# Start-up reordering: biases and the first sequence's query loads moved to the ScalarE queue, early function load, earlier constants and xT loads, TensorE warm-up matmuls

A Trainium2 kernel in raw Bass, reviewed for correctness before it was run.

## The reference

~~~python
import numpy as np
import jax
import jax.numpy as jnp
def _softmax(x, axis=-1):
    return jax.nn.softmax(x, axis=axis)
def _gelu(x):
    return jax.nn.gelu(x, approximate=True)
def _silu(x):
    return jax.nn.silu(x)
def _sigmoid(x):
    return jax.nn.sigmoid(x)
def _layernorm(x, axis=-1, eps=1e-05):
    m = jnp.mean(x, axis=axis, keepdims=True)
    v = jnp.var(x, axis=axis, keepdims=True)
    return (x - m) / jnp.sqrt(v + eps)
def _scatter_add(tgt, idx, src, axis=0):
    return tgt.at[idx].add(src)
def _segment_sum(src, seg, n):
    return jax.ops.segment_sum(src, seg, n)
kernel_name = 'mk_seq_postln_d1_jaxref_r8_889007'
def setup_inputs(seed: int=0):
    np.random.seed(seed)
    _w = jnp.asarray
    def _L0_attn_setup():
        import jax, jax.numpy as jnp
        import numpy as np
        D_MODEL = 128
        N_HEADS = 16
        LAMBDA = 0.5
        EPS = 1e-09
        key = jax.random.key(seed)
        ks = jax.random.split(key, 5)
        B, L, D = (2, 256, D_MODEL)
        scale = 1.0 / np.sqrt(D)
        return {'x': jax.random.normal(ks[0], (B, L, D), dtype=jnp.float32), 'Wq': jax.random.normal(ks[1], (D, D), dtype=jnp.float32) * scale, 'bq': jnp.zeros((D,), dtype=jnp.float32), 'Wk': jax.random.normal(ks[2], (D, D), dtype=jnp.float32) * scale, 'bk': jnp.zeros((D,), dtype=jnp.float32), 'Wv': jax.random.normal(ks[3], (D, D), dtype=jnp.float32) * scale, 'bv': jnp.zeros((D,), dtype=jnp.float32), 'Wo': jax.random.normal(ks[4], (D, D), dtype=jnp.float32) * scale, 'bo': jnp.zeros((D,), dtype=jnp.float32)}
    _L0_attn_in = _L0_attn_setup()
    def _L0_ffn_setup():
        import jax, jax.numpy as jnp
        import numpy as np
        JITTER_EPS = 0.01
        def phi_routing(logits, jitter_eps=JITTER_EPS):
            m, sel = jax.lax.top_k(logits, 2)
            T, E = logits.shape
            m1 = m[:, :1]
            factor1 = jnp.maximum(jnp.abs(logits), m1)
            mask1 = (m1 - logits) / factor1 > 2.0 * jitter_eps
            p1 = jax.nn.softmax(jnp.where(mask1, -jnp.inf, logits), axis=-1)
            mult1 = jnp.take_along_axis(p1, sel[:, :1], axis=-1)
            m2 = m[:, 1:2]
            factor2 = jnp.maximum(jnp.abs(logits), m2)
            mask2 = (m2 - logits) / factor2 > 2.0 * jitter_eps
            drop_top1 = jnp.arange(E)[None, :] == sel[:, :1]
            p2 = jax.nn.softmax(jnp.where(mask2 | drop_top1, -jnp.inf, logits), axis=-1)
            mult2 = jnp.take_along_axis(p2, sel[:, 1:2], axis=-1)
            return (jnp.concatenate([mult1, mult2], axis=-1), sel)
        key = jax.random.key(seed)
        k = jax.random.split(key, 5)
        B, S, H, F, E = (1, 64, 128, 512, 8)
        return {'hidden_states': jax.random.normal(k[0], (B, S, H), jnp.float32), 'gate_w': jax.random.normal(k[1], (E, H), jnp.float32) * 0.02, 'w1': jax.random.normal(k[2], (E, F, H), jnp.float32) * 0.02, 'w2': jax.random.normal(k[3], (E, H, F), jnp.float32) * 0.02, 'w3': jax.random.normal(k[4], (E, F, H), jnp.float32) * 0.02}
    _L0_ffn_in = _L0_ffn_setup()
    _d = {'L0_attn_x': _L0_attn_in['x'], 'L0_attn_Wq': _L0_attn_in['Wq'], 'L0_attn_bq': _L0_attn_in['bq'], 'L0_attn_Wk': _L0_attn_in['Wk'], 'L0_attn_bk': _L0_attn_in['bk'], 'L0_attn_Wv': _L0_attn_in['Wv'], 'L0_attn_bv': _L0_attn_in['bv'], 'L0_attn_Wo': _L0_attn_in['Wo'], 'L0_attn_bo': _L0_attn_in['bo'], 'L0_ffn_gate_w': _L0_ffn_in['gate_w'], 'L0_ffn_w1': _L0_ffn_in['w1'], 'L0_ffn_w2': _L0_ffn_in['w2'], 'L0_ffn_w3': _L0_ffn_in['w3']}
    _x0 = _d['L0_attn_x']
    _d['L0_attn_x'] = jax.random.normal(jax.random.fold_in(jax.random.key(seed), 1), (16, 512, 128), dtype=_x0.dtype)
    del _x0
    return _d
def reference(L0_attn_x, L0_attn_Wq, L0_attn_bq, L0_attn_Wk, L0_attn_bk, L0_attn_Wv, L0_attn_bv, L0_attn_Wo, L0_attn_bo, L0_ffn_gate_w, L0_ffn_w1, L0_ffn_w2, L0_ffn_w3):
    def _L0_attn_ref(x, Wq, bq, Wk, bk, Wv, bv, Wo, bo):
        import jax, jax.numpy as jnp
        import numpy as np
        D_MODEL = 128
        N_HEADS = 16
        LAMBDA = 0.5
        EPS = 1e-09
        B, L, D = x.shape
        H = N_HEADS
        dk = D // H
        def heads(y):
            return y.reshape(B, L, H, dk).transpose(0, 2, 1, 3)
        Q = heads(x @ Wq.T + bq)
        K = heads(x @ Wk.T + bk)
        V = heads(x @ Wv.T + bv)
        scores = jnp.einsum('bhqd,bhkd->bhqk', Q, K) / jnp.sqrt(jnp.float32(dk))
        probs = jax.nn.softmax(scores, axis=-1)
        intervened = probs.at[:, :, :, 0].set(0.0)
        denom = jnp.clip(intervened.sum(axis=-1, keepdims=True), 1e-09, None)
        intervened = intervened / denom
        combined = probs + LAMBDA * (intervened - probs)
        attn_out = jnp.einsum('bhqk,bhkd->bhqd', combined, V)
        attn_out = attn_out.transpose(0, 2, 1, 3).reshape(B, L, D)
        return attn_out @ Wo.T + bo
    def _L0_ffn_ref(hidden_states, gate_w, w1, w2, w3):
        import jax, jax.numpy as jnp
        import numpy as np
        JITTER_EPS = 0.01
        def phi_routing(logits, jitter_eps=JITTER_EPS):
            m, sel = jax.lax.top_k(logits, 2)
            T, E = logits.shape
            m1 = m[:, :1]
            factor1 = jnp.maximum(jnp.abs(logits), m1)
            mask1 = (m1 - logits) / factor1 > 2.0 * jitter_eps
            p1 = jax.nn.softmax(jnp.where(mask1, -jnp.inf, logits), axis=-1)
            mult1 = jnp.take_along_axis(p1, sel[:, :1], axis=-1)
            m2 = m[:, 1:2]
            factor2 = jnp.maximum(jnp.abs(logits), m2)
            mask2 = (m2 - logits) / factor2 > 2.0 * jitter_eps
            drop_top1 = jnp.arange(E)[None, :] == sel[:, :1]
            p2 = jax.nn.softmax(jnp.where(mask2 | drop_top1, -jnp.inf, logits), axis=-1)
            mult2 = jnp.take_along_axis(p2, sel[:, 1:2], axis=-1)
            return (jnp.concatenate([mult1, mult2], axis=-1), sel)
        B, S, H = hidden_states.shape
        E = w1.shape[0]
        x = hidden_states.reshape(-1, H)
        logits = x @ gate_w.T
        routing_weights, selected = phi_routing(logits)
        T = x.shape[0]
        wte = jnp.zeros((T, E), x.dtype).at[jnp.arange(T)[:, None], selected].add(routing_weights)
        out = jnp.zeros_like(x)
        for e in range(E):
            h = jax.nn.silu(x @ w1[e].T) * (x @ w3[e].T)
            out = out + wte[:, e:e + 1] * (h @ w2[e].T)
        return out.reshape(B, S, H)
    x = L0_attn_x
    x = _layernorm(x + _L0_attn_ref(x, L0_attn_Wq, L0_attn_bq, L0_attn_Wk, L0_attn_bk, L0_attn_Wv, L0_attn_bv, L0_attn_Wo, L0_attn_bo), axis=-1)
    x = _layernorm(x + _L0_ffn_ref(x, L0_ffn_gate_w, L0_ffn_w1, L0_ffn_w2, L0_ffn_w3), axis=-1)
    return x
_drawn_inputs = setup_inputs
def setup_inputs(seed=0):
    import zlib
    import numpy as np
    out = dict(_drawn_inputs(seed))
    spreads = {'L0_attn_bq': (0.0, 0.756),
     'L0_attn_bk': (0.0, 0.8),
     'L0_attn_bv': (0.0, 0.1),
     'L0_attn_bo': (0.0, 0.1)}
    factors = {'L0_ffn_gate_w': 3.968, 'L0_ffn_w1': 3.481, 'L0_ffn_w2': 3.463, 'L0_ffn_w3': 3.464}
    for name, (base, spread) in spreads.items():
        noise = np.random.default_rng([zlib.crc32(name.encode()), seed]).standard_normal(out[name].shape)
        drawn = base * np.exp(spread * noise) if base else spread * noise
        out[name] = jnp.asarray(drawn.astype(out[name].dtype))
    for name, factor in factors.items():
        out[name] = (out[name] * factor).astype(out[name].dtype)
    return out
~~~

## The kernel before

This version passed the check below.

Parts that the change does not touch are left out, as marked.

~~~python
from contextlib import ExitStack
import numpy as np
import concourse.bass as bass
from concourse import mybir
P = 128
NB, L, D = 16, 512, 128
NH = 16
DK = D // NH
NT = NB * L
QC = L // P
HG = 4
NG = NH // HG
VW = 32
PARTS = 3
KR = PARTS * PARTS * DK
MR = 2
E, F = 8, 512
FC = F // P
HALVES = 2
TK = HALVES * P
REGION = NT + TK
FULL = 2 * NT // TK - (E - 1)
TILES = FULL + (2 * NT - FULL * TK) // P + E - 1
ROUTED = NB - 3
FIRST = 2 * ROUTED * L // TK - (E - 1)
ROW = 132
SKIP = 1 << 20
IDLE = 24
EPS = 1e-5
JITTER2 = 0.02
SCALE = float(1.0 / np.sqrt(np.float32(DK)))
BIG = 3.0e38
def layer(nc, xT, x, wqT, wkT, wvT, woT, bq, bk, bv, bo, gateT, w1T, w3T, w2T, out):
    f32, bf16, i32 = mybir.dt.float32, mybir.dt.bfloat16, mybir.dt.int32
    ALU, ACT, AXX = mybir.AluOpType, mybir.ActivationFunctionType, mybir.AxisListType.X
    parts_d = nc.dram_tensor("parts_d", [2, 2, PARTS, DK, NH * L], bf16).ap()
    y_d = nc.dram_tensor("y_d", [2 * NT, D], f32).ap()
    rows_d = nc.dram_tensor("rows_d", [E * REGION + E * TK, ROW], f32).ap()
# ... lines 39 to 42 left out
    with ctx:
        def sb(name, shape, dt=f32):
            return ctx.enter_context(nc.sbuf_tensor(name + "_sb", shape, dt))
        def sem(name):
            return ctx.enter_context(nc.semaphore(name))
        regions = [sb(f"region{n}", [P, E * F]) for n in range(4)]
        QS = [regions[n][:, :].bitcast(bf16).rearrange("p (h q) -> p h q", h=NH) for n in (0, 1)]
        KS = [regions[n][:, :].bitcast(bf16).rearrange("p (h q) -> p h q", h=NH) for n in (2, 3)]
        W1, W3, W2 = regions[0], regions[2], regions[1]
        pt_flat = [sb(f"probs{n}", [P, HG * QC * L]) for n in range(2)]
        PT = [t[:, :].rearrange("p (j c q) -> p j c q", j=HG, c=QC) for t in pt_flat]
# ... lines 54 to 59 left out
        xgate = [sb(f"x_gate{n}", [P, QC, E]) for n in range(3)]
        pregate = sb("pregate", [P, QC, E])
        bq_sb, bk_sb = sb("bq", [D, 1]), sb("bk", [D, 1])
        bv_sb, bo_sb = sb("bv", [P, D]), sb("bo", [P, D])
        gate_sb = sb("gate", [D, E])
        ident = sb("ident", [P, P])
        upper = sb("upper", [P, P])
        ones = sb("ones", [P, P])
        full = [sb(f"full_{n}", [P, L]) for n in "qk"]
        qk_parts = [sb(f"{n}_parts", [P, PARTS, L], bf16) for n in "qk"]
        VE = [sb(f"values{n}", [P, QC, NH, VW]) for n in range(2)]
        notkey0 = sb("notkey0", [P, 1])
        rowmax = [sb(f"rowmax{n}", [P, HG * QC]) for n in range(2)]
        negmax = [sb(f"negmax{n}", [HG * QC, P]) for n in range(2)]
        negmax_parts = [sb(f"negmax_parts{n}", [HG * QC, MR, P], bf16) for n in range(2)]
        TN = sb("TN", [P, NG, L // VW, VW])
        recips = sb("recips", [P, 2, NG * QC * HG])
        T1, T2 = (sb(n, [P, NG, L // VW, DK]) for n in ("T1", "T2"))
        attn = sb("attn", [P, L // VW, NG, DK])
        attnT = sb("attnT", [D, L])
        attn_out = sb("attn_out", [P, QC, D + E])
        ysum = sb("ysum", [P, QC, D])
        stats = sb("stats", [P, QC, 6])
        meanvar = sb("meanvar", [P, QC, 2])
        minushalf, rstd = (sb(n, [P, QC]) for n in ("minushalf", "rstd"))
        xn = sb("xn", [P, QC, D])
        LL = sb("logits", [P, 2, QC, E])
# ... lines 87 to 91 left out
        H = sb("H", [P, 2, QC, E])
# ... lines 93 to 104 left out
        XE = [sb(f"sent{n}", [P, QC, 2, ROW]) for n in range(2)]
# ... lines 106 to 117 left out
        def psum(name, banks):
            return ctx.enter_context(nc.psum_tensor(name, [P, banks, L], f32))
# ... lines 120 to 124 left out
        RING, YRING = 6, 3
        values_flat = VE[0][:, :, :, :].rearrange("p c h v -> p (c h v)")
        XG = [values_flat[:, n * HALVES * ROW:(n + 1) * HALVES * ROW].rearrange("p (w r) -> p w r", w=HALVES)
              for n in range(RING)]
        parts_flat = [t[:, :, :].rearrange("p t q -> p (t q)").bitcast(f32) for t in qk_parts]
        XGT = [parts_flat[1][:, n * TK:(n + 1) * TK] for n in range(2)]
        at = 0
        SG = [carve(0, at + n * FC * TK, FC * TK).rearrange("p (c q) -> p c q", c=FC) for n in range(2)]
        at += 2 * FC * TK
        HH = [carve(0, at + n * FC * TK, FC * TK).rearrange("p (c q) -> p c q", c=FC) for n in range(2)]
        at += 2 * FC * TK
        YO = [carve(0, at + n * TK, TK).rearrange("p (w d) -> p w d", w=HALVES) for n in range(YRING)]
        W1T, W3T = ([t[:, :] for t in ts] for ts in (xT_sb, full))
        up_ps, lin_ps = (mx_ps[n][:, :, :].rearrange("p k (c q) -> p (k c) q", q=TK) for n in range(2))
        xgt_ps, y_ps = ring_ps[0][:, 0, :], ring_ps[1][:, 0, :]
        def tile_by_expert(first, last):
            words = (last - first) * E
            return [parts_flat[0][0:1, n * words:(n + 1) * words].rearrange("p (t e) -> p t e", e=E) for n in range(2)]
        FRING, RRING = 6, 4
        def carve3(n):
            return carve(1, n * L, L).rearrange("p (c d) -> p c d", c=QC)
        Y0, Y1 = ([carve3(FRING * k + n) for n in range(FRING)] for k in range(2))
        RES = [carve3(2 * FRING + n) for n in range(RRING)]
        sum_ps = [mx_ps[n // 2][:, n % 2, :] for n in range(4)]
        s_weights_qk, s_weights_qk_last = sem("weights_qk"), 16 * 4
        s_weights, s_weights_last = sem("weights"), 16 * 8
        s_const, s_woh = sem("constants"), sem("halved_wo")
        s_pre, s_logits, s_mags = sem("gate_sum_step"), sem("logits_done"), sem("magnitudes_done")
        s_ones, s_const_dve = sem("rows_of_ones"), sem("constants_dve")
        s_pool_const = sem("pool_constant")
        s_xT, s_x = [sem(f"xT_loaded{n}") for n in range(2)], sem("x_loaded")
        s_split, s_split_step = sem("qk_split"), sem("qk_split_step")
        s_k0_split, s_k0_step = sem("first_k_split"), sem("first_k_split_step")
        s_parts_stored = [sem(f"{n}_parts_stored") for n in "qk"]
        s_qk_loaded, UNIT_LOADS = [sem(f"qk_loaded{n}") for n in range(2 * NG)], 16 * 2 * PARTS
        s_v_step = sem("values_without_key0")
        s_mx_ready, s_mx_done = sem("mx_ready"), sem("mx_done")
        s_m_split, s_m_split_step = sem("m_split"), sem("m_split_step")
        s_m_loaded = [sem(f"m_loaded{n}") for n in range(2)]
        s_ring_ready, s_ring_done = sem("ring_ready"), sem("ring_done")
        s_pv_ready, s_acc_drained = sem("pv_ready"), sem("acc_drained")
        s_norm, s_at = sem("norm_step"), sem("attn_transposed")
# ... lines 167 to 185 left out
        UNITS, STEPS = NB * NG, 2 * QC
        PERIODS = range(-3 * NG, NB * NG)
# ... lines 188 to 191 left out
        BEHIND = {(0, 5): ("px", -2), (1, 3): ("v0", 1), (1, 4): ("v1", 1), (2, 2): ("wo0", -1), (2, 3): ("wo1", -1),
                  (3, 1): ("q", 3), (3, 5): ("k", 3)}
        ONCE = {(-2 * NG, 0): ("gc", 0), (-2 * NG + 1, 0): ("gw", 0)}
        ROUTE = {(0, 1): 0, (0, 2): 1, (0, 3): 2, (0, 4): 3, (1, 1): 4, (1, 6): 5}
# ... lines 196 to 213 left out
        TAIL_RING = {(1, 1): ("px", NB - 2), (4, 0): ("wo0", NB - 1), (4, 1): ("wo1", NB - 1),
                     (15, 1): ("px", NB - 1)}
        TAIL = ring_count
# ... lines 217 to 219 left out
        def bank_of(n):
            return ring_ps[n % 3 if n < TAIL else 2][:, 0, :]
        def qk_loaded(u):
            return s_qk_loaded[u % (2 * NG)], UNIT_LOADS * (u // (2 * NG) + 1)
        def split_no(b, which):
# ... lines 225 to 233 left out
        def is_tile(t):
            return 0 <= t < TILES
        SPARE, SENT = 16, 16 * 2 * QC
        NORM, LN, RT, SENT_STEPS, OFFS = 6, 2 * QC, 20, 4, QC + 1
        block = ctx.enter_context(nc.Block())
        @block.sync
        def _(sp):
            def load_xT(b):
                if is_seq(b - 2):
                    sp.wait_ge(s_ring_ready, ring_at["v1", b - 2] + 1)
                sp.dma_start(xT_sb[b % 2][:, :], xT[:, b * L:(b + 1) * L]).then_inc(s_xT[b % 2], 16)
            load_xT(0)
            for dst, src in ((wq_sb, wqT), (wk_sb, wkT), (bq_sb, bq), (bk_sb, bk)):
                sp.dma_start(dst[:, :], src).then_inc(s_weights_qk, 16)
            for dst, src in ((wvg_sb[:, 0:D], wvT), (gate_sb[:, :], gateT)):
                sp.dma_start(dst, src).then_inc(s_weights, 16)
            for j in range(HG):
                sp.dma_start(wo_sb[VW * j:VW * (j + 1), :],
                             woT.rearrange("(g j d) n -> j g d n", j=HG, d=DK)[j]).then_inc(s_weights, 16)
            sp.dma_start(bv_sb[:, :], bv.to_broadcast([P, D])).then_inc(s_weights, 16)
            sp.dma_start(bo_sb[:, :], bo.to_broadcast([P, D])).then_inc(s_weights, 16)
            def load_x(b):
                if is_seq(b - 1):
                    sp.wait_ge(s_ysum, b)
                sp.dma_start(x_sb[:, :, :], x_b[b]).then_inc(s_x, 16)
            def store_parts(b, which):
                sp.wait_ge(*split_done(b, which))
                if is_seq(b - 2):
                    for g in range(NG):
                        sp.wait_ge(*qk_loaded(NG * (b - 2) + g))
                sp.dma_start(parts_d[b % 2, which].rearrange("t d (h q) -> (d h) t q", q=L),
                             qk_parts[which][:, :, :]).then_inc(s_parts_stored[which], 16)
            def load_qk(u):
                b, g = divmod(u, NG)
                if g == 0:
                    sp.wait_ge(s_parts_stored[0], 16 * (b + 1))
                    sp.wait_ge(s_parts_stored[1], 16 * (b + 1))
                if is_unit(u - 2 * NG):
                    sp.wait_ge(s_ring_ready, ring_at["st", u - 2 * NG, 15] + 1)
                else:
                    sp.wait_ge(s_ones, b % 2 + 1)
                heads = slice(HG * g * L, HG * (g + 1) * L)
                stored_q, stored_k = (parts_d[b % 2, which][:, :, heads] for which in range(2))
                s_loaded = qk_loaded(u)[0]
                for a in range(PARTS):
                    rows = slice(PARTS * DK * a, PARTS * DK * (a + 1))
                    sp.dma_start(QS[b % 2][rows, HG * g:HG * (g + 1), :],
                                 stored_q[a].unsqueeze(1).to_broadcast([DK, PARTS, HG * L])).then_inc(s_loaded, 16)
                    sp.dma_start(KS[b % 2][rows, HG * g:HG * (g + 1), :],
                                 stored_k.rearrange("t d q -> d t q")).then_inc(s_loaded, 16)
            def move_negmax(u):
                b, g = divmod(u, NG)
                sp.wait_ge(s_m_split, u + 1)
                for t in range(MR):
                    sp.dma_start(QS[b % 2][KR + t:KR + t + 1, HG * g:HG * (g + 1), :]
                                 .rearrange("o h (c q) -> o (h c) q", c=QC),
                                 negmax_parts[u % 2][:, t, :]).then_inc(s_m_loaded[u % 2], 16)
            def load_weights(u, s_loaded, *weights):
                sp.wait_ge(s_ring_ready, ring_at["st", u, 15] + 1)
                words = slice(E * F // NG * (u % NG), E * F // NG * (u % NG + 1))
                for dst, src in weights:
                    sp.dma_start(dst[:, words], src[:, words]).then_inc(s_loaded, 16)
            for p in PERIODS:
                b, g = divmod(p, NG)
                if is_unit(p + 1):
                    move_negmax(p + 1)
                if g == 0 and is_seq(b - 1):
                    load_x(b - 1)
                if g == 1 and is_seq(b + 2):
                    store_parts(b + 2, 0)
                if g == 2:
                    if is_seq(b + 2):
                        store_parts(b + 2, 1)
                    if 0 < b + 3 < NB:
                        load_xT(b + 3)
                if is_unit(p + 6):
                    load_qk(p + 6)
                if UNITS - 2 * NG < p <= UNITS - NG:
                    load_weights(p - 1, s_w13, (W1, w1T), (W3, w3T))
                elif p > UNITS - NG:
                    load_weights(p - 1, s_w2, (W2, w2T))
            def pad_ends():
                sp.wait_ge(s_ends, 1)
                for e in range(E):
                    end = sp.value_load(end_i[0:1, e:e + 1], min_val=0, max_val=E * REGION - TK)
                    sp.dma_start(rows_d[bass.ds(end, TK), :].rearrange("(w p) r -> p w r", w=HALVES),
                                 padrow[:, :].unsqueeze(1).to_broadcast([P, HALVES, ROW])).then_inc(s_pad, 16)
            load_x(NB - 1)
            sp.wait_ge(s_scattered, SPARE + SENT * ROUTED)
# ... lines 323 to 341 left out
            def final_load(b):
                if b >= FRING:
                    sp.wait_ge(s_f_sum, b - FRING + 1)
                for s, rows in enumerate((Y0, Y1)):
                    sp.dma_start(rows[b % FRING], y_f[s, b]).then_inc(s_f_in[b % FRING], 16)
            def final_store(b):
                sp.wait_ge(s_f_norm, b + 1)
# ... lines 349 to 359 left out
        def _(pe):
            def ring_bank(*what):
                n = ring_at[what]
                if n >= 3:
                    pe.wait_ge(s_ring_done, n - 2 if n < TAIL else n)
                return bank_of(n)
            def maxima(u, k):
# ... lines 367 to 370 left out
                if k == 0:
                    pe.wait_ge(*qk_loaded(u))
                h = HG * g + k // 2
                for i in range(2):
# ... lines 375 to 378 left out
            def scores(u, i):
# ... lines 380 to 384 left out
                nc.tensor.matmul(bank, KS[b % 2][0:KR + MR, h, P * c:P * (c + 1)],
                                 QS[b % 2][0:KR + MR, h, :], start=True, stop=True).then_inc(s_ring_ready, 1)
            def values(u, c):
                b, g = divmod(u, NG)
# ... lines 389 to 403 left out
            def behind(name, b):
# ... lines 405 to 410 left out
                elif name == "gc":
                    pe.wait_ge(s_weights, s_weights_last)
                    pe.wait_ge(s_const, 1)
                    pe.wait_ge(s_woh, 1)
                    nc.tensor.matmul(bank[:, 0:E], centre[:, :], gate_sb[:, :], start=True, stop=True)
# ... lines 416 to 437 left out
                    nc.tensor.matmul(bank[:, 0:QC * E], upper[:, :], Hs[:, :, :], start=True, stop=True)
                    last = nc.tensor.matmul(bank[:, QC * E:2 * QC * E], ones[:, :], Hs[:, :, :],
                                            start=True, stop=True)
                last.then_inc(s_ring_ready, 1)
            pe.wait_ge(s_weights_qk, s_weights_qk_last)
            for p in PERIODS:
                b, g = divmod(p, NG)
                for k in range(STEPS):
                    if is_unit(p):
                        scores(p, 2 * k)
                    if is_unit(p + 2):
                        maxima(p + 2, k)
                    if is_unit(p):
                        scores(p, 2 * k + 1)
                    if is_unit(p - 1) and k % 2 == 1:
                        values(p - 1, k // 2)
                    if k == 1 and is_unit(p + 1):
                        negmax_to_rows(p + 1)
                    if (p, k) in ONCE:
                        behind(*ONCE[p, k])
                    if (g, k) in BEHIND:
                        name, off = BEHIND[g, k]
                        if is_seq(b + off):
                            behind(name, b + off)
            def tile_in(t):
# ... lines 463 to 522 left out
            for n in range(IDLE):
                nc.tensor.matmul(acc_ps[:, 0, :], KS[1][:, 0, 0:P], KS[1][:, 0, :], start=True, stop=True)
            for b in range(NB):
                pe.wait_ge(s_f_in[b % FRING], 16 * 2 * (b // FRING + 1))
                if b >= 4:
                    pe.wait_ge(s_f_norm, b - 3)
                for n, part in enumerate((Y0, Y1)):
                    last = nc.tensor.matmul(sum_ps[b % 4], ident[:, :], part[b % FRING].rearrange("p c d -> p (c d)"),
                                            start=(n == 0), stop=(n == 1))
                last.then_inc(s_f_sum, 1)
        @block.scalar
        def _(act):
            act.wait_ge(s_weights_qk, s_weights_qk_last)
            def ring_bank(*what):
                act.wait_ge(s_ring_ready, ring_at[what] + 1)
                return bank_of(ring_at[what])
            def exp_chunk(u, i):
                if i == 0 and u >= 2:
                    act.wait_ge(s_pv_ready, u - 1)
                nc.scalar.activation(PT[u % 2][:, i // QC, i % QC, :], ring_bank("st", u, i),
                                     ACT.Exp, scale=SCALE).then_inc(s_ring_done, 1)
            def negmax_rows(u):
                if u >= 2:
                    act.wait_ge(s_m_split, u - 1)
                nc.scalar.activation(negmax[u % 2][:, :], ring_bank("mT", u)[0:HG * QC, 0:P], ACT.Copy)\
                  .then_inc(s_ring_done, 1)
            def behind(name, b):
                if name == "gc":
                    act.wait_ge(s_weights, s_weights_last)
                    nc.scalar.activation(wog_sb[:, 0:D], wo_sb[:, :], ACT.Copy, scale=0.5).then_inc(s_woh, 1)
                bank = ring_bank(name, b)
                if name in ("q", "k"):
                    which = int(name == "k")
                    if b > 0:
                        act.wait_ge(*split_done(b - 1, which))
                    done = nc.scalar.activation(full[which][:, :], bank, ACT.Identity, bias=(bq_sb, bk_sb)[which][:, 0:1])
                elif name == "gc":
# ... lines 560 to 564 left out
                elif name in ("v0", "v1"):
                    chunks = slice(QC // 2 * int(name[1:]), QC // 2 * (int(name[1:]) + 1))
                    if b == 0:
                        act.wait_ge(s_const_dve, 10)
                    if b >= 2:
                        act.wait_ge(s_pv_ready, NG * (b - 1))
                    if b >= 3:
                        act.wait_ge(s_pre, 2 * (b - 2))
                    rows = bank[:, 0:QC // 2 * (D + E)].rearrange("p (c d) -> p c d", c=QC // 2)
                    nc.scalar.activation(xgate[b % 3][:, chunks, :], rows[:, :, D:D + E], ACT.Copy)
                    done = nc.scalar.activation(VE[b % 2][:, chunks, :, DK:2 * DK],
                                                rows[:, :, 0:D].rearrange("p c (h d) -> p c h d", h=NH), ACT.Copy)
                elif name in ("wo0", "wo1"):
                    chunks = slice(QC // 2 * int(name[2:]), QC // 2 * (int(name[2:]) + 1))
                    if b > 0:
                        act.wait_ge(s_ysum, b)
                        act.wait_ge(s_pre, 2 * b)
                    done = nc.scalar.activation(attn_out[:, chunks, :], bank[:, 0:QC // 2 * (D + E)]
                                                .rearrange("p (c d) -> p c d", c=QC // 2), ACT.Copy)
                elif name == "px":
                    done = nc.scalar.activation(prefix[:, :, :, :], bank[:, 0:2 * QC * E]
                                                .rearrange("p (s c e) -> p s c e", s=2, c=QC), ACT.Copy)
                done.then_inc(s_ring_done, 1)
            def magnitudes(b):
                act.wait_ge(s_logits, b + 1)
                if b > 0:
                    act.wait_ge(s_rt, RT * b)
                nc.scalar.activation(mags[:, :, :], LL[:, 0, :, :], ACT.Abs).then_inc(s_mags, 1)
            def routing_exp(b):
                act.wait_ge(s_rt, RT * b + 8)
                nc.scalar.activation(expd[:, :, :, :], dist[:, :, :, :], ACT.Exp, scale=-1.0).then_inc(s_expd, 1)
            for p in PERIODS:
                b, g = divmod(p, NG)
                for k in range(STEPS):
                    if is_unit(p):
                        exp_chunk(p, 2 * k)
                        exp_chunk(p, 2 * k + 1)
                    if k == 1 and is_unit(p + 1):
                        negmax_rows(p + 1)
                    if (p, k) in ONCE:
                        behind(*ONCE[p, k])
                    if (g, k) in BEHIND:
                        name, off = BEHIND[g, k]
                        if is_seq(b + off):
                            behind(name, b + off)
                    if (g, k) == (3, 6) and is_seq(b - 1):
                        magnitudes(b - 1)
                    if (g, k) == (0, 4) and is_seq(b - 2):
                        routing_exp(b - 2)
            def copy_weights(t):
                if t >= 2:
                    act.wait_ge(s_lin, t - 1)
                if t == FIRST:
                    act.wait_ge(s_tab_done, 3)
                expert = act.value_load(woff_i[0:1, t:t + 1], min_val=0, max_val=(E - 1) * F)
                for to, held in ((W1T, W1), (W3T, W3)):
                    nc.scalar.activation(to[t % 2], held[:, bass.ds(expert, F)], ACT.Copy, scale=2.0)\
                      .then_inc(s_w_copied, 1)
            def tile_in(t):
                act.wait_ge(s_xgt_ready, t + 1)
                n = P * halves(t)
                nc.scalar.activation(XGT[t % 2][:, 0:n], xgt_ps[:, TK * (t % 2):TK * (t % 2) + n], ACT.Copy)\
                  .then_inc(s_xgt, 1)
            act.wait_ge(s_tab_done, 1)
            act.wait_ge(s_w13, 16 * 2 * NG)
            act.wait_ge(*split_done(NB - 1, 1))
            copy_weights(0)
            act.wait_ge(s_parts_stored[1], 16 * NB)
            tile_in(0)
            for t in range(TILES):
                if is_tile(t + 1):
                    copy_weights(t + 1)
                act.wait_ge(s_up, t + 1)
                if t == 0:
                    act.wait_ge(s_pv_ready, UNITS - 1)
                n = P * halves(t)
                nc.scalar.activation(SG[t % 2][:, :, 0:n], up_ps[:, :, 0:n], ACT.Silu).then_inc(s_silu, 1)
# ... lines 642 to 650 left out
            for b in range(NB):
                act.wait_ge(s_f_rstd, 3 * (b + 1))
                if b >= RRING:
                    act.wait_ge(s_f_stored[b % RRING], 16 * (b // RRING))
                for c in range(QC):
                    last = nc.scalar.activation(RES[b % RRING][:, c, :], sum_ps[b % 4][:, P * c:P * (c + 1)], ACT.Identity,
                                                scale=f_rstd[:, b % 2, c:c + 1], bias=f_shift[:, b % 2, c:c + 1])
                last.then_inc(s_f_norm, 1)
        @block.vector
        def _(dve):
            V = nc.vector
            step_of = [0]
            def cst(ins):
                step_of[0] += 1
                ins.then_inc(s_const_dve, 1)
                dve.wait_ge(s_const_dve, step_of[0])
            two_ones = float(np.array([0x3F803F80], np.uint32).view(np.float32)[0])
            V.memset(regions[2][64:P, :], two_ones).then_inc(s_ones, 1)
            dve.wait_ge(s_ring_done, ring_at["k", 0] + 1)
            exact, parts = full[1], qk_parts[1]
            V.tensor_copy(parts[:, 0, :], exact[:, :]).then_inc(s_k0_step, 1)
            dve.wait_ge(s_k0_step, 1)
            V.tensor_tensor(exact[:, :], exact[:, :], parts[:, 0, :], ALU.subtract).then_inc(s_k0_step, 1)
            dve.wait_ge(s_k0_step, 2)
            V.tensor_copy(parts[:, 1, :], exact[:, :]).then_inc(s_k0_step, 1)
            dve.wait_ge(s_k0_step, 3)
            V.tensor_tensor(parts[:, 2, :], exact[:, :], parts[:, 1, :], ALU.subtract).then_inc(s_k0_split, 1)
            V.memset(regions[3][64:P, :], two_ones).then_inc(s_ones, 1)
            dve.wait_ge(s_const, 1)
            for n in range(2):
                cst(V.memset(XE[n][:, :, :, :], 0.0))
                cst(V.memset(VE[n][:, :, :, :], 0.0))
                cst(V.memset(VE[n][:, :, :, 2 * DK], 1.0))
                cst(V.memset(VE[n][:, :, :, 2 * DK + 1], 1.0))
                cst(V.tensor_scalar(VE[n][:, 0, :, 2 * DK + 1], VE[n][:, 0, :, 2 * DK + 1], notkey0[:, 0:1],
                                    None, ALU.mult))
            def maxima(u, k):
                n = STEPS * u + k
                if k == 0 and u >= 2:
                    dve.wait_ge(s_ring_ready, ring_at["mT", u - 2] + 1)
                dve.wait_ge(s_mx_ready, n + 1)
                V.tensor_reduce(rowmax[u % 2][:, 2 * k:2 * k + 2], mx_ps[n % 2][:, :, :], axis=AXX, op=ALU.max,
                                negate=True).then_inc(s_mx_done, 1)
            def sums_by_query(u):
                b, g = divmod(u, NG)
                if g == 0 and b > 0:
                    dve.wait_ge(s_norm, NORM * b)
                dve.wait_ge(s_pv_ready, u + 1)
                V.transpose(TN[:, g, :, :].rearrange("p c v -> p (c v)"), acc_ps[:, 0, :]).then_inc(s_acc_drained, 1)
            SUMS = TN[:, :, :, :].rearrange("p g c v -> p (g c) v")
            z, z2 = SUMS[:, :, 2 * DK], SUMS[:, :, 2 * DK + 1]
# ... lines 702 to 736 left out
            def route(rb, part):
# ... lines 738 to 740 left out
                def best(s, step):
                    V.tensor_reduce(top[:, s, :], LL[:, s, :, :], axis=AXX, op=ALU.max).then_inc(s_rt, 1)
                    rt(step + 1)
                    V.scalar_tensor_tensor(out=dist[:, s, :, :], in0=LL[:, s, :, :], scalar=-1.0,
                                           in1=per_chunk(top[:, s, :]), op0=ALU.mult, op1=ALU.add).then_inc(s_rt, 1)
                def first_of_best(s, step):
                    rt(step)
                    V.scalar_tensor_tensor(out=absl[:, :, :], in0=dist[:, s, :, :], scalar=0.0, in1=rev[:, :, :],
                                           op0=ALU.is_equal, op1=ALU.mult).then_inc(s_rt, 1)
                    rt(step + 1)
                    V.tensor_reduce(rank[:, :], absl[:, :, :], axis=AXX, op=ALU.max).then_inc(s_rt, 1)
# ... lines 752 to 755 left out
                elif part == 1:
# ... lines 757 to 759 left out
                    V.scalar_tensor_tensor(out=L2, in0=H1, scalar=-BIG, in1=L1,
                                           op0=ALU.mult, op1=ALU.add).then_inc(s_rt, 1)
                    rt(6)
                    best(1, 6)
# ... lines 764 to 769 left out
                elif part == 3:
                    dve.wait_ge(s_mags, rb + 1)
                    V.tensor_tensor(factor[:, :, :, :], per_choice(mags[:, :, :]),
                                    top[:, :, :].unsqueeze(3).to_broadcast([P, 2, QC, E]), ALU.max).then_inc(s_rt, 1)
                    rt(13)
                    V.scalar_tensor_tensor(out=kept[:, :, :, :], in0=factor[:, :, :, :], scalar=JITTER2,
                                           in1=dist[:, :, :, :], op0=ALU.mult, op1=ALU.is_ge).then_inc(s_rt, 1)
                elif part == 4:
                    rt(14)
# ... lines 779 to 802 left out
            tile_no, expert, row0, woff = (tab[:, n, :] for n in range(4))
            def whole_tiles(n, rows):
                tb(V.tensor_copy(tabi[:, :], n))
                tb(V.tensor_scalar(tabi[:, :], tabi[:, :], rows.bit_length() - 1, None, ALU.logical_shift_right))
# ... lines 807 to 814 left out
            def tile_places(first, last):
# ... lines 816 to 827 left out
                tb(V.tensor_reduce(no, gn, axis=AXX, op=ALU.add))
            def tile_rows(first, last, rows):
                which = slice(first, last)
                no = tab[:, 4, 0:last - first]
# ... lines 832 to 844 left out
            def first_tables():
                dve.wait_ge(s_parts_stored[0], 16 * NB)
                dve.wait_ge(s_offs, OFFS * ROUTED + 1)
                tb(V.memset(padded[:, :, :], 0.0))
# ... lines 849 to 969 left out
        def _(pool):
            G = nc.gpsimd
            step_of = [0]
            def cst(ins):
                step_of[0] += 1
                ins.then_inc(s_pool_const, 1)
                pool.wait_ge(s_pool_const, step_of[0])
            cst(G.memset(ones[:, :], 1.0))
            cst(G.affine_select(out=ident[:, :], in_=ones[:, :], compare_op=ALU.is_equal, fill=0.0, base=0,
# ... lines 979 to 996 left out
            cst(G.memset(padrow[:, D:D + 1].bitcast(i32), SKIP))
            G.memset(rank[:, :], 0.0).then_inc(s_const, 1)
            def split_negmax(u):
                pool.wait_ge(s_ring_done, ring_at["mT", u] + 1)
# ... lines 1001 to 1006 left out
            def split_qk(b, which):
# ... lines 1008 to 1010 left out
                if b > 0:
                    pool.wait_ge(s_parts_stored[which], 16 * b)
                G.tensor_copy(parts[:, 0, :], exact[:, :]).then_inc(s_split_step, 1)
                pool.wait_ge(s_split_step, 3 * n + 1)
# ... lines 1015 to 1019 left out
            def values_without_key0(b):
# ... lines 1021 to 1024 left out
                G.tensor_tensor(VEb[:, :, :, 0:DK], VEb[:, :, :, DK:2 * DK],
                                bv_sb[:, :].rearrange("p (h d) -> p h d", h=NH).unsqueeze(1)
                                           .to_broadcast([P, QC, NH, DK]), ALU.add).then_inc(s_v_step, 1)
                pool.wait_ge(s_v_step, 3 * b + 1)
                G.tensor_scalar(VEb[:, 0, :, DK:2 * DK], VEb[:, 0, :, 0:DK], notkey0[:, 0:1], None,
                                ALU.mult).then_inc(s_v_step, 1)
                G.tensor_copy(VEb[:, 1:QC, :, DK:2 * DK], VEb[:, 1:QC, :, 0:DK]).then_inc(s_v_step, 1)
            def normalise(b):
                SUMS = TN[:, :, :, :].rearrange("p g c v -> p (g c) v")
# ... lines 1034 to 1037 left out
                pool.wait_ge(s_norm, NORM * b + 3)
                G.tensor_tensor(by_head(T1), SUMS[:, :, 0:DK], per_head(0), ALU.mult).then_inc(s_norm, 1)
                G.tensor_tensor(by_head(T2), SUMS[:, :, DK:2 * DK], per_head(1), ALU.mult).then_inc(s_norm, 1)
                pool.wait_ge(s_norm, NORM * b + 5)
                if b > 0:
# ... lines 1043 to 1045 left out
            def add_bo(b):
# ... lines 1047 to 1049 left out
                G.tensor_tensor(x_sb[:, :, :], x_sb[:, :, :],
                                bo_sb[:, :].unsqueeze(1).to_broadcast([P, QC, D]), ALU.add).then_inc(s_xb, 1)
            def residual(b):
                pool.wait_ge(s_ring_done, ring_at["wo1", b] + 1)
# ... lines 1054 to 1061 left out
            def inverse_deviation(b):
                pool.wait_ge(s_ln, LN * (b + 1))
                if b > 0:
                    pool.wait_ge(s_xn, b)
                G.tensor_scalar(rstd[:, :], meanvar[:, :, 1], EPS, None, ALU.add).then_inc(s_rstd, 1)
                pool.wait_ge(s_rstd, 2 * b + 1)
                pool.wait_ge(s_pre, 2 * b + 1)
                G.tensor_tensor(pregate[:, :, :], pregate[:, :, :],
                                bog_sb[:, :].unsqueeze(1).to_broadcast([P, QC, E]), ALU.add).then_inc(s_pre, 1)
                G.tensor_tensor(rstd[:, :], rstd[:, :], minushalf[:, :], ALU.pow).then_inc(s_rstd, 1)
                pool.wait_ge(s_rstd, 2 * b + 2)
# ... lines 1073 to 1076 left out
                G.tensor_tensor(LL[:, 0, :, :], pregate[:, :, :],
                                rstd[:, :].unsqueeze(2).to_broadcast([P, QC, E]), ALU.mult).then_inc(s_logits, 1)
            def send_x(b):
                pool.wait_ge(s_xn, b + 1)
                if b >= 2:
                    pool.wait_ge(s_scattered, SPARE + SENT * (b - 1))
                for s in range(2):
                    G.tensor_scalar(XE[b % 2][:, :, s, 0:D], xn[:, :, :], 0.5, None, ALU.mult).then_inc(s_sent_step, 1)
                G.tensor_copy(XE[b % 2][:, :, :, D].bitcast(i32).rearrange("p c s -> p s c"), dest[:, :, :])\
                 .then_inc(s_sent_step, 1)
                pool.wait_ge(s_sent_step, SENT_STEPS * b + 3)
                G.tensor_scalar(dest[:, :, :], dest[:, :, :], float(L), None, ALU.add).then_inc(s_sent_step, 1)
            def count_rows(b):
                pool.wait_ge(s_ring_done, ring_at["px", b] + 1)
# ... lines 1091 to 1094 left out
                if b > 0:
                    pool.wait_ge(s_offs, OFFS * b)
                G.tensor_copy(offs[:, 0, :], offs[:, QC, :] if b > 0 else eoff[:, :]).then_inc(s_offs, 1)
                for c in range(QC):
                    pool.wait_ge(s_offs, OFFS * b + 1 + c)
                    G.tensor_tensor(offs[:, c + 1, :], offs[:, c, :], prefix[:, 1, c, :], ALU.add).then_inc(s_offs, 1)
            def scatter(b, s, chunks=range(QC)):
                pool.wait_ge(s_rt, RT * (b + 1))
                pool.wait_ge(s_sent_step, SENT_STEPS * (b + 1))
                for c in chunks:
                    G.indirect_dma_start(rows_d, bass.IndirectOffsetOnAxis(ap=pos[b % 2][:, s, c:c + 1], axis=0),
                                         XE[b % 2][:, c, s, :], None).then_inc(s_scattered, 16)
            r = E * REGION
            G.dma_start(rows_d[r:r + E * TK, :].rearrange("(e p) w -> p e w", p=P),
# ... lines 1109 to 1181 left out
_SHAPES = {
# ... lines 1183 to 1186 left out
def kernel(**inputs):
# ... lines 1188 to 1206 left out
    args = [nc.dram_tensor(k, list(_SHAPES[k]), mybir.dt.float32, kind="ExternalInput").ap() for k in _SHAPES]
    out = nc.dram_tensor("out", [NT, D], mybir.dt.float32, kind="ExternalOutput").ap()
# ... lines 1209 to 1212 left out
~~~

## The change

The change shortens the time before the first attention unit runs. The q/k biases and the replicated query rows of sequence 0 are issued from the ScalarE DMA queue, so SyncE has fewer transfers to issue before the first key loads. A one-column activation brings in ScalarE's functions early, VectorE clears its first value and send buffers before the first key split, and xT for sequence 2 is requested sooner. TensorE issues spare matmuls during the first two maxima units so that its clock is up when real work begins.

~~~diff
--- before.py
+++ after.py
@@ -68,8 +68,9 @@
         full = [sb(f"full_{n}", [P, L]) for n in "qk"]
         qk_parts = [sb(f"{n}_parts", [P, PARTS, L], bf16) for n in "qk"]
         VE = [sb(f"values{n}", [P, QC, NH, VW]) for n in range(2)]
         notkey0 = sb("notkey0", [P, 1])
+        warm = sb("warm", [P, 1])
         rowmax = [sb(f"rowmax{n}", [P, HG * QC]) for n in range(2)]
         negmax = [sb(f"negmax{n}", [HG * QC, P]) for n in range(2)]
         negmax_parts = [sb(f"negmax_parts{n}", [HG * QC, MR, P], bf16) for n in range(2)]
         TN = sb("TN", [P, NG, L // VW, VW])
@@ -145,14 +146,15 @@
             return carve(1, n * L, L).rearrange("p (c d) -> p c d", c=QC)
         Y0, Y1 = ([carve3(FRING * k + n) for n in range(FRING)] for k in range(2))
         RES = [carve3(2 * FRING + n) for n in range(RRING)]
         sum_ps = [mx_ps[n // 2][:, n % 2, :] for n in range(4)]
-        s_weights_qk, s_weights_qk_last = sem("weights_qk"), 16 * 4
+        s_weights_qk, s_weights_qk_last = sem("weights_qk"), 16 * 2
+        s_biases_qk = sem("biases_qk")
         s_weights, s_weights_last = sem("weights"), 16 * 8
         s_const, s_woh = sem("constants"), sem("halved_wo")
         s_pre, s_logits, s_mags = sem("gate_sum_step"), sem("logits_done"), sem("magnitudes_done")
         s_ones, s_const_dve = sem("rows_of_ones"), sem("constants_dve")
-        s_pool_const = sem("pool_constant")
+        s_pool_const, s_warm = sem("pool_constant"), sem("functions_loaded")
         s_xT, s_x = [sem(f"xT_loaded{n}") for n in range(2)], sem("x_loaded")
         s_split, s_split_step = sem("qk_split"), sem("qk_split_step")
         s_k0_split, s_k0_step = sem("first_k_split"), sem("first_k_split_step")
         s_parts_stored = [sem(f"{n}_parts_stored") for n in "qk"]
@@ -242,9 +244,9 @@
                 if is_seq(b - 2):
                     sp.wait_ge(s_ring_ready, ring_at["v1", b - 2] + 1)
                 sp.dma_start(xT_sb[b % 2][:, :], xT[:, b * L:(b + 1) * L]).then_inc(s_xT[b % 2], 16)
             load_xT(0)
-            for dst, src in ((wq_sb, wqT), (wk_sb, wkT), (bq_sb, bq), (bk_sb, bk)):
+            for dst, src in ((wq_sb, wqT), (wk_sb, wkT)):
                 sp.dma_start(dst[:, :], src).then_inc(s_weights_qk, 16)
             for dst, src in ((wvg_sb[:, 0:D], wvT), (gate_sb[:, :], gateT)):
                 sp.dma_start(dst, src).then_inc(s_weights, 16)
             for j in range(HG):
@@ -276,10 +278,11 @@
                 stored_q, stored_k = (parts_d[b % 2, which][:, :, heads] for which in range(2))
                 s_loaded = qk_loaded(u)[0]
                 for a in range(PARTS):
                     rows = slice(PARTS * DK * a, PARTS * DK * (a + 1))
-                    sp.dma_start(QS[b % 2][rows, HG * g:HG * (g + 1), :],
-                                 stored_q[a].unsqueeze(1).to_broadcast([DK, PARTS, HG * L])).then_inc(s_loaded, 16)
+                    if b > 0:
+                        sp.dma_start(QS[b % 2][rows, HG * g:HG * (g + 1), :],
+                                     stored_q[a].unsqueeze(1).to_broadcast([DK, PARTS, HG * L])).then_inc(s_loaded, 16)
                     sp.dma_start(KS[b % 2][rows, HG * g:HG * (g + 1), :],
                                  stored_k.rearrange("t d q -> d t q")).then_inc(s_loaded, 16)
             def move_negmax(u):
                 b, g = divmod(u, NG)
@@ -303,10 +306,12 @@
                     store_parts(b + 2, 0)
                 if g == 2:
                     if is_seq(b + 2):
                         store_parts(b + 2, 1)
-                    if 0 < b + 3 < NB:
+                    if 2 < b + 3 < NB:
                         load_xT(b + 3)
+                if (b, g) in ((-2, 2), (-1, 0)):
+                    load_xT(b + 3)
                 if is_unit(p + 6):
                     load_qk(p + 6)
                 if UNITS - 2 * NG < p <= UNITS - NG:
                     load_weights(p - 1, s_w13, (W1, w1T), (W3, w3T))
@@ -446,8 +451,12 @@
                     if is_unit(p):
                         scores(p, 2 * k)
                     if is_unit(p + 2):
                         maxima(p + 2, k)
+                    if p + 2 in (0, 1):
+                        for n in range(2):
+                            nc.tensor.matmul(acc_ps[:, 0, :], QS[0][0:KR, HG * (p + 2), 0:P],
+                                             KS[0][0:KR, HG * (p + 2), :], start=True, stop=True)
                     if is_unit(p):
                         scores(p, 2 * k + 1)
                     if is_unit(p - 1) and k % 2 == 1:
                         values(p - 1, k // 2)
@@ -531,9 +540,13 @@
                                             start=(n == 0), stop=(n == 1))
                 last.then_inc(s_f_sum, 1)
         @block.scalar
         def _(act):
-            act.wait_ge(s_weights_qk, s_weights_qk_last)
+            for dst, src in ((bq_sb, bq), (bk_sb, bk)):
+                nc.scalar.dma_start(dst[:, :], src).then_inc(s_biases_qk, 16)
+            act.wait_ge(s_pool_const, 1)
+            nc.scalar.activation(warm[:, :], ones[:, 0:1], ACT.Identity).then_inc(s_warm, 1)
+            act.wait_ge(s_biases_qk, 16 * 2)
             def ring_bank(*what):
                 act.wait_ge(s_ring_ready, ring_at[what] + 1)
                 return bank_of(ring_at[what])
             def exp_chunk(u, i):
@@ -584,8 +597,16 @@
                 elif name == "px":
                     done = nc.scalar.activation(prefix[:, :, :, :], bank[:, 0:2 * QC * E]
                                                 .rearrange("p (s c e) -> p s c e", s=2, c=QC), ACT.Copy)
                 done.then_inc(s_ring_done, 1)
+            def load_first_queries(u):
+                act.wait_ge(s_parts_stored[0], 16)
+                act.wait_ge(s_ones, 1)
+                for a in range(PARTS):
+                    rows = slice(PARTS * DK * a, PARTS * DK * (a + 1))
+                    nc.scalar.dma_start(QS[0][rows, HG * u:HG * (u + 1), :],
+                                        parts_d[0, 0, a, :, HG * u * L:HG * (u + 1) * L].unsqueeze(1)
+                                        .to_broadcast([DK, PARTS, HG * L])).then_inc(qk_loaded(u)[0], 16)
             def magnitudes(b):
                 act.wait_ge(s_logits, b + 1)
                 if b > 0:
                     act.wait_ge(s_rt, RT * b)
@@ -606,8 +627,11 @@
                     if (g, k) in BEHIND:
                         name, off = BEHIND[g, k]
                         if is_seq(b + off):
                             behind(name, b + off)
+                            if b + off == 0 and name in ("k", "v"):
+                                for u in (0, 1) if name == "k" else (2, 3):
+                                    load_first_queries(u)
                     if (g, k) == (3, 6) and is_seq(b - 1):
                         magnitudes(b - 1)
                     if (g, k) == (0, 4) and is_seq(b - 2):
                         routing_exp(b - 2)
@@ -665,8 +689,17 @@
                 ins.then_inc(s_const_dve, 1)
                 dve.wait_ge(s_const_dve, step_of[0])
             two_ones = float(np.array([0x3F803F80], np.uint32).view(np.float32)[0])
             V.memset(regions[2][64:P, :], two_ones).then_inc(s_ones, 1)
+            def clear(n):
+                cst(V.memset(VE[n][:, :, :, :], 0.0))
+                cst(V.memset(VE[n][:, :, :, 2 * DK], 1.0))
+                cst(V.memset(VE[n][:, :, :, 2 * DK + 1], 1.0))
+                cst(V.tensor_scalar(VE[n][:, 0, :, 2 * DK + 1], VE[n][:, 0, :, 2 * DK + 1], notkey0[:, 0:1],
+                                    None, ALU.mult))
+                cst(V.memset(XE[n][:, :, :, :], 0.0))
+            dve.wait_ge(s_const, 1)
+            clear(0)
             dve.wait_ge(s_ring_done, ring_at["k", 0] + 1)
             exact, parts = full[1], qk_parts[1]
             V.tensor_copy(parts[:, 0, :], exact[:, :]).then_inc(s_k0_step, 1)
             dve.wait_ge(s_k0_step, 1)
@@ -675,16 +708,9 @@
             V.tensor_copy(parts[:, 1, :], exact[:, :]).then_inc(s_k0_step, 1)
             dve.wait_ge(s_k0_step, 3)
             V.tensor_tensor(parts[:, 2, :], exact[:, :], parts[:, 1, :], ALU.subtract).then_inc(s_k0_split, 1)
             V.memset(regions[3][64:P, :], two_ones).then_inc(s_ones, 1)
-            dve.wait_ge(s_const, 1)
-            for n in range(2):
-                cst(V.memset(XE[n][:, :, :, :], 0.0))
-                cst(V.memset(VE[n][:, :, :, :], 0.0))
-                cst(V.memset(VE[n][:, :, :, 2 * DK], 1.0))
-                cst(V.memset(VE[n][:, :, :, 2 * DK + 1], 1.0))
-                cst(V.tensor_scalar(VE[n][:, 0, :, 2 * DK + 1], VE[n][:, 0, :, 2 * DK + 1], notkey0[:, 0:1],
-                                    None, ALU.mult))
+            clear(1)
             def maxima(u, k):
                 n = STEPS * u + k
                 if k == 0 and u >= 2:
                     dve.wait_ge(s_ring_ready, ring_at["mT", u - 2] + 1)
~~~

## The check

The check is the build for the chip, then a run in the instruction-level simulator with its race detector on. The run must end, and the outputs must be finite and agree with the reference within bounds. The ways it can end:

A. it passes
B. a data race: two accesses to the same memory (SBUF, PSUM or DRAM) that nothing orders, a PSUM bank conflict among them
C. a semaphore race: a wait that different increments can meet, or an increment or clear that is not ordered with a wait and can change what the wait sees
D. deadlock or hang: instructions wait on each other for ever, whether the build finds the cycle, the simulator stops, or the run times out
E. NaN or inf turns up in an output or on the way
F. wrong values: finite, but they differ from the reference by more than the check allows
G. a read of memory that was never written or still holds another tile's data, or an access out of bounds
H. the build refuses the kernel: no space, an operand or instruction that the hardware rules do not allow, or a check of the builder such as low-precision accumulation
I. the chip stops the program with an error

## The review, before the run

**Query loads of sequence 0 (highest risk).** `load_qk` now issues the Q copy only under `if b > 0:`. For units 0 to 3 SyncE therefore adds only the three K transfers, 3 × 16 = 48, to `s_qk_loaded[u]`. The target is unchanged: `UNIT_LOADS = 16 * 2 * PARTS` = 96. The other 48 must come from `load_first_queries(u)` on ScalarE.

That function has one call site: `if b + off == 0 and name in ("k", "v"):`, then `for u in (0, 1) if name == "k" else (2, 3)`. The names come from `BEHIND`, which holds `px`, `v0`, `v1`, `wo0`, `wo1`, `q` and `k`. There is no `"v"`. ScalarE's own `behind` handles `elif name in ("v0", "v1")`, and SyncE uses `ring_at["v1", b - 2]`. A bare `"v"` would leave `done` unbound there. So only `("k", 0)`, at period -9, step 5, matches. Units 0 and 1 are loaded; units 2 and 3 never are.

**Trace.**
- Unit 0: 48 from SyncE plus 48 from ScalarE is 96, so `maxima(0, 0)` passes at p = -2.
- Unit 1: the same count, and it passes at p = -1.
- p = 0, k = 0: TensorE issues `scores(0, 0)`, then `maxima(2, 0)` reaches `pe.wait_ge(*qk_loaded(u))`, which needs `s_qk_loaded[2] >= 96`. It stops at 48.

The next unit on that semaphore is 10. `load_qk(10)` first waits for `ring_at["st", 2, 15]`, which TensorE never reaches. SyncE also stops: `store_parts(2, 0)` at p = 1 waits for `qk_loaded` of units 0 to 3. ScalarE, VectorE and GpSimd then run out of TensorE output. No other line adds to that semaphore. The missing Q rows are not read, because the wait precedes the read.

**Other places checked.**
- ScalarE waiting inside `load_first_queries`: it needs `s_parts_stored[0] >= 16`. SyncE stores that at p = -7 after GpSimd's q split, which needs only `("q", 0)`, already drained. There is no cycle here.
- Q destination: region 0 has no earlier writer, and the `s_ones` wait is harmless. The shapes match the former SyncE transfer.
- Mixed SyncE and ScalarE increments on one semaphore: the wait asks for the full total, so no partial count satisfies it.
- Biases: two transfers give 32, and ScalarE waits `s_biases_qk, 16 * 2`. TensorE's `s_weights_qk` total drops to 32, matching two transfers.
- `warm`: it reads `ones` after `s_pool_const >= 1`, the memset of `ones`. Later accesses shown only read `ones`. `s_warm` has no waiter, which is harmless.
- Warm-up matmuls: each set follows `maxima(p + 2, k)`, whose first step waits for that unit. They read only rows `0:KR`, while `move_negmax` writes rows from KR up. `acc_ps` has no reader until unit 0's values at p = 1. Stale written-bits are cleared by a later `start=True`, in line with the Trainium skill's page "PSUM — Partial Sum Buffer".
- `clear(0)` and `clear(1)`: five `cst` steps each, ten in all, matching `act.wait_ge(s_const_dve, 10)`. `notkey0` is ordered by `s_const`.
- Early `load_xT(2)` at p = -4: it waits for `("v1", 0)`, which TensorE issues at p = -3. That needs xT 0, xT 1 (requested at p = -6) and earlier ring drains, none of which SyncE issues later. xT 1, 2 and 3 are each loaded once.
- Space: one more [P, 1] tile and two more semaphores are small additions.
- Numerics: no arithmetic changed.

**Least trust:** the name test that guards `load_first_queries`, which matches half of the units it must serve.

Chances: A 2%, B 1%, C 1%, D 94%, E 0.3%, F 0.4%, G 0.6%, H 0.6%, I 0.1%.
Forecast: D.

## The result

The version deadlocked.

~~~text
DeadlockException: Deadlock detected!
simulate(): machine quiescent with 41 timeline(s) still parked — deadlock:
  core 0 I-112: parked on SemWait { wait: SyncWait { sync_type: semaphore, id: 132, ant_name: Some("m_split"), wait_mode: sem_ge_imm, wait_value: Some(2), wait_reg: None }, receive_overhead_ns: 0 }
  core 0 I-12354: parked on SemWait { wait: SyncWait { sync_type: semaphore, id: 136, ant_name: Some("ring_ready"), wait_mode: sem_ge_imm, wait_value: Some(13), wait_reg: None }, receive_overhead_ns: 8 }
  core 0 I-12356: parked on DeviceAcquire { device: Engine { engine: Activation, component: WAIT_STAGE }, role: OTHER, parts: DeviceParts { mask: 65535, mode: 0 } }
  core 0 I-12358: parked on DeviceAcquire { device: Engine { engine: Activation, component: WAIT_STAGE }, role: OTHER, parts: DeviceParts { mask: 65535, mode: 0 } }
  core 0 I-12360: parked on DeviceAcquire { device: Engine { engine: Activation, component: WAIT_STAGE }, role: OTHER, parts: DeviceParts { mask: 65535, mode: 0 } }
  core 0 I-12362: parked on DeviceAcquire { device: Engine { engine: Activation, component: WAIT_STAGE }, role: OTHER, parts: DeviceParts { mask: 65535, mode: 0 } }
  core 0 I-12364: parked on DeviceAcquire { device: Engine { engine: Activation, component: WAIT_STAGE }, role: OTHER, parts: DeviceParts { mask: 65535, mode: 0 } }
  core 0 I-12366: parked on DeviceAcquire { device: Engine { engine: Activation, component: WAIT_STAGE }, role: OTHER, parts: DeviceParts { mask: 65535, mode: 0 } }
  core 0 I-12368: parked on DeviceAcquire { device: Engine { engine: Activation, component: WAIT_STAGE }, role: OTHER, parts: DeviceParts { mask: 65535, mode: 0 } }
  core 0 I-12370: parked on DeviceAcquire { device: Engine { engine: Activation, component: WAIT_STAGE }, role: OTHER, parts: DeviceParts { mask: 65535, mode: 0 } }
  core 0 I-12378: parked on DeviceAcquire { device: Engine { engine: Activation, component: ISSUE_QUEUE }, role: OTHER, parts: DeviceParts { mask: 65535, mode: 0 } }
  core 0 I-16985: parked on SemWait { wait: SyncWait { sync_type: semaphore, id: 130, ant_name: Some("mx_ready"), wait_mode: sem_ge_imm, wait_value: Some(17), wait_reg: None }, receive_overhead_ns: 7 }
  core 0 I-16987: parked on DeviceAcquire { device: Engine { engine: DVE, component: WAIT_STAGE }, role: OTHER, parts: DeviceParts { mask: 65535, mode: 0 } }
  core 0 I-16989: parked on DeviceAcquire { device: Engine { engine: DVE, component: WAIT_STAGE }, role: OTHER, parts: DeviceParts { mask: 65535
~~~

## The repair

A later version passed the same check. Against the failing version:

~~~diff
--- before.py
+++ after.py
@@ -618,24 +618,27 @@
                 b, g = divmod(p, NG)
                 for k in range(STEPS):
                     if is_unit(p):
                         exp_chunk(p, 2 * k)
                         exp_chunk(p, 2 * k + 1)
                     if k == 1 and is_unit(p + 1):
                         negmax_rows(p + 1)
                     if (p, k) in ONCE:
                         behind(*ONCE[p, k])
+                        if ONCE[p, k] == ("gw", 0):
+                            for u in (0, 1):
+                                load_first_queries(u)
                     if (g, k) in BEHIND:
                         name, off = BEHIND[g, k]
                         if is_seq(b + off):
                             behind(name, b + off)
-                            if b + off == 0 and name in ("k", "v"):
-                                for u in (0, 1) if name == "k" else (2, 3):
+                            if (name, b + off) == ("v1", 0):
+                                for u in (2, 3):
                                     load_first_queries(u)
                     if (g, k) == (3, 6) and is_seq(b - 1):
                         magnitudes(b - 1)
                     if (g, k) == (0, 4) and is_seq(b - 2):
                         routing_exp(b - 2)
             def copy_weights(t):
                 if t >= 2:
                     act.wait_ge(s_lin, t - 1)
                 if t == FIRST:
~~~

## Which parts matter

Each of these was run through the same check:

- only the part of the repair at lines 627 to 627 (from `if (g, k) in BEHIND:`) of the failing version: failed with a data race ("RaceCondition: Single-core race (core 0) / WRITE(region0_sb) without proper synchronization with prior op WRITE(region0_sb) that updates qk_loaded0 to 16, but this WRITE only waited on qk_loaded0 >= 0. Both are SDMA packets (numbered per (queue, engine) ring, over the whole run, in the order their producers registered them): prior is packets on HWDGE queue of Activation (qActDynamicHW) engines 0,1,2,3,4,5,6,7 (#2 on engine 0); current is packets on HWDGE queue of Activation (qActDynamicHW) engines 0,1,2,3,4,5,6,7 (#8 on engine 0): same ring (engine 0), b")
- only the part of the repair at lines 631 to 632 (from `if b + off == 0 and name in ("k", "v"):`) of the failing version: deadlocked, as before

## Why

The fault is the pair of lines on ScalarE that should load the queries of sequence 0:

`if b + off == 0 and name in ("k", "v"):`
`for u in (0, 1) if name == "k" else (2, 3):`

The names come from `BEHIND`: `px`, `v0`, `v1`, `wo0`, `wo1`, `q`, `k`. No entry is called `"v"`, so only `("k", 0)` matches, at p = -9, k = 5. `load_first_queries` runs for units 0 and 1 and never for units 2 and 3.

The change also put SyncE's query copy under `if b > 0:`. For unit 2 SyncE adds three key transfers, 3 × 16 = 48. The wait is still `UNIT_LOADS = 16 * 2 * PARTS` = 96. The other 48 have no issuer.

In TensorE's code order at p = 0, k = 0 come `scores(0, 0)`, then `maxima(2, 0)` with `pe.wait_ge(*qk_loaded(u))`, then `scores(0, 1)`, and at k = 1 `negmax_to_rows(1)`. TensorE waits at `maxima(2, 0)`. The increment it needs comes from a call that ScalarE's stream does not contain, neither earlier nor later. The next user of that semaphore is unit 10, loaded by SyncE at p = 4, and SyncE never gets there.

The message fits at three places.
- VectorE wants `mx_ready` at 17. In `maxima`, n + 1 = 17 gives n = 16 = `STEPS` × 2 + 0, which is unit 2, step 0. All 16 steps of units 0 and 1 were done, so their queries had arrived.
- An activation wants `ring_ready` at 13. By TensorE's issue order, q0, k0, gc, gw, q1, k1, v0, v1, mT of unit 0, q2 and k2 take ring entries 0 to 10. `scores(0, 0)` is 11 and `scores(0, 1)` is 12, so `exp_chunk(0, 1)` waits for 13. The ring table is left out above; this numbering is a count.
- `m_split` at 2 is `move_negmax(1)`, which SyncE issues first at p = 0. It needs the `mT` of unit 1, which TensorE issues after its stop.

TensorE's own line lies beyond the part of the message that is printed.

The repair changes two places. The new test `if (name, b + off) == ("v1", 0):` names an entry that exists and loads units 2 and 3. This supplies the missing 48 and cures the deadlock. It also removes the `"k"` trigger, so the call after `("gw", 0)` becomes the only one for units 0 and 1. The two parts therefore need each other, as the partial runs show.

- With only the `gw` insertion, units 0 and 1 are loaded twice. On ScalarE's queue the two biases are packets #0 and #1, unit 0 is #2 to #4, unit 1 is #5 to #7, and the repeat of unit 0 begins at #8. The reported race on `region0_sb` is between #2 and #8.
- With only the lines at 631 to 632, nothing loads units 0 and 1, so by the code TensorE stops at `maxima(0, 0)`. The run reports a deadlock; its message is not printed.

The move of units 0 and 1 from `k` to `gw` is not what cures the original deadlock, since those units completed in the failing run. Keeping the old structure and replacing `"v"` with `"v1"` should be enough (not run). What the move gains is not shown. By the code, it lets ScalarE drain `gc` and `gw` before it waits for the stored query parts.

The bias queue, the `warm` activation, the spare matmuls, the `clear` order and the earlier `load_xT` have no part in the fault.

## On a chip

Yes, it would hang on a chip too: no instruction that an engine can still reach raises that semaphore from 48 to 96, so TensorE would wait until the execution times out. This rests on the code and on the Trainium skill's page "Debugging Trainium Hangs", which gives an unsatisfiable semaphore wait as a cause of kernel hangs; nothing above was run on a chip.

## The review in hindsight

The review named the cause and the letter. The deciding step was to list the names in `BEHIND` and compare them with the test: "There is no `"v"`." It then counted 48 increments against a wait for 96 on unit 2 and placed the stop at `maxima(2, 0)`, after `scores(0, 0)`. The waits for `mx_ready` at 17 and `ring_ready` at 13 fit that place.

One detail is wrong. The review says "SyncE also stops: `store_parts(2, 0)` at p = 1". SyncE stops one period earlier. At p = 0 the loop begins with `if is_unit(p + 1):` and `move_negmax(p + 1)`, which waits for `s_m_split` at 2. That value depends on `negmax_to_rows(1)`, which TensorE issues at p = 0, k = 1, after its own stop. Following SyncE's loop from p = 0 would have shown it. The forecast does not depend on it.

## What to carry to other kernels

When half of the transfers behind a semaphore move to another engine and the wait keeps its total, count the increments from both issuers for every unit, not only the first. When a call is selected by comparing strings with a schedule table, check each string against the entries that the table really holds; a name that matches nothing drops the call with no build error. When a call is moved, remove the old one in the same step: the partial runs gave a race where both calls stayed and a deadlock where neither did.
